# A change to a kernel

A Trainium2 kernel in Tile for eight cores. Each change is traced through the code before it is run; then its result is given, and at the end why.

## The inputs

From the reference program:

~~~python
kernel_name = 'mk_adaln_d1_jaxref_r4_254cea'
~~~

The reference program's inputs, by name, type and shape, before any split over the cores:

~~~text
L0_attn_x: bfloat16 [4, 2048, 256]
L0_attn_qkv_w: bfloat16 [256, 768]
L0_attn_qkv_b: bfloat16 [768]
L0_attn_out_w: bfloat16 [256, 256]
L0_attn_out_b: bfloat16 [256]
L0_ffn_gate_w: bfloat16 [16, 256]
L0_ffn_gate_bias: bfloat16 [16]
L0_ffn_w1: bfloat16 [16, 192, 256]
L0_ffn_w2: bfloat16 [16, 256, 192]
L0_ffn_w3: bfloat16 [16, 192, 256]
L0_ffn_ws1: bfloat16 [192, 256]
L0_ffn_ws2: bfloat16 [256, 192]
L0_ffn_ws3: bfloat16 [192, 256]
L0_c: bfloat16 [4, 256]
L0_wmod: bfloat16 [256, 1536]
~~~

## The kernel

This version passes the check below.

~~~python
import numpy as np
import ml_dtypes
from concourse import mybir
import concourse.bass as bass
BF = mybir.dt.bfloat16
F32 = mybir.dt.float32
I32 = mybir.dt.int32
ACT = mybir.ActivationFunctionType
OP = mybir.AluOpType
AX = mybir.AxisListType
B, T, D = 4, 2048, 256
H, HD = 16, 16
E, I = 16, 192
NCH = 4
MT = 26
FREE = 256
def input_shard_spec():
    ab = ("core_a", "core_b")
    return {"L0_attn_x": (ab, None, None), "L0_c": (ab, None)}
def _tables():
    bf = ml_dtypes.bfloat16
    inv = 1.0 / 10000.0 ** (np.arange(0, HD, 2, dtype=np.float32) / HD)
    fr = np.arange(T, dtype=np.float32)[:, None] * inv[None, :].astype(np.float32)
    rope = np.concatenate([np.sin(fr), np.cos(fr)], -1).astype(np.float32)
    S = rope[:, 0::2].T
    C = rope[:, 1::2].T
    C16 = np.concatenate([C, C], 0)
    S16 = np.concatenate([S, S], 0)
    tab = np.zeros((2, 128, 2, T), np.float32)
    mask = np.zeros((2, 128, 64), np.float32)
    for par in range(2):
        perm = np.concatenate(
            [np.concatenate([t * 128 + par * 64 + np.arange(64), t * 128 + (1 - par) * 64 + np.arange(64)]) for t in range(16)]
        )
        tab[par, :, 0] = np.tile(C16[:, perm], (8, 1))
        tab[par, :, 1] = np.tile(S16[:, perm], (8, 1))
        p = np.arange(64)
        mask[par, :64] = (p[:, None] <= p[None, :]).astype(np.float32)
        mask[par, 64:] = float(par)
    p = np.arange(128)
    cols = np.stack(
        [(p // 16) % 2 == 0, (p // 16) % 2 == 1, p % 32 == 16, p % 32 == 0], 1
    ).astype(np.float32)
    misc = np.zeros((128, 136), np.float32)
    misc[:, :128] = np.eye(128)
    misc[:, 128:136] = (p[:, None] // 16) == np.arange(8)[None, :]
    return tab.astype(bf), mask.astype(bf), cols, misc.astype(bf), np.eye(128, dtype=np.float32)
def kernel(tc, ins, outs):
    nc = tc.nc
    out = outs[0]
    x = ins["L0_attn_x"]
    tab, mask, cols, misc, ident32 = _tables()
    tab_d = nc.inline_tensor(tab, name="ropetab")
    mask_d = nc.inline_tensor(mask, name="masktab")
    cols_d = nc.inline_tensor(cols, name="colstab")
    misc_d = nc.inline_tensor(misc, name="misctab")
    id32_d = nc.inline_tensor(ident32, name="ident32tab")
    idx16 = np.zeros((128, 2, 16), np.int32)
    idx16[:] = 15 - np.arange(16)[None, None, :]
    idx4 = np.zeros((128, 8), np.int32)
    idx4[:] = 3 - (np.arange(8) % 4)[None, :]
    idx_d = nc.inline_tensor(np.concatenate([idx16.reshape(128, 32), idx4], 1), name="idxtab")
    comb_d = [nc.dram_tensor(f"comb_dram{c}", [E, 256], BF) for c in range(NCH)]
    from contextlib import ExitStack
    with ExitStack() as st:
        const = st.enter_context(tc.sbuf_pool(name="const", bufs=1))
        wk = st.enter_context(tc.sbuf_pool(name="wk", bufs=2))
        pp = st.enter_context(tc.sbuf_pool(name="pp", bufs=4))
        rp = st.enter_context(tc.sbuf_pool(name="rp", bufs=8))
        ps_s = st.enter_context(tc.psum_pool(name="ps_s", bufs=2))
        ps_a = st.enter_context(tc.psum_pool(name="ps_a", bufs=1))
        ps_y = st.enter_context(tc.psum_pool(name="ps_y", bufs=1))
        ps_g = st.enter_context(tc.psum_pool(name="ps_g", bufs=2))
        def gu(shape, dt, name):
            return ps_g.tile(shape, dt, name=name, tag="gu")
        pid = nc.sync.partition_id()
        par = nc.sync.snap(pid % 2)
        opar = nc.sync.snap(1 - par)
        def raw(shape, name):
            return rp.tile(shape, BF, name=name, tag="raw")
        xt = [raw([128, 4, D], f"xt{c}") for c in range(NCH)]
        xv = x[:, :, :].rearrange("b (t two i) d -> (b two) i t d", two=2, i=64)
        c_col = const.tile([128, 2], BF, name="c_col")
        nc.scalar.dma_start(out=c_col[:], in_=ins["L0_c"][0, :].rearrange("(k p) -> p k", p=128))
        wqkv = [raw([128, 768], f"wqkv{k}") for k in range(2)]
        wmod = const.tile([128, 2, 1536], BF, name="wmod")
        nc.sync.dma_start(out=xt[0][0:64], in_=xv[bass.ds(par, 1), :, 0:4, :])
        nc.sync.dma_start(out=xt[0][64:128], in_=xv[bass.ds(opar, 1), :, 0:4, :])
        nc.scalar.dma_start(out=wmod[:], in_=ins["L0_wmod"][:, :].rearrange("(k p) n -> p k n", p=128))
        for k in range(2):
            nc.scalar.dma_start(out=wqkv[k][:], in_=ins["L0_attn_qkv_w"][128 * k : 128 * k + 128, :])
        miscs = const.tile([128, 136], BF, name="miscs")
        nc.gpsimd.dma_start(out=miscs[:], in_=misc_d[:, :])
        identb = miscs[:, 0:128]
        colc = const.tile([128, 4], F32, name="colc")
        nc.gpsimd.dma_start(out=colc[:], in_=cols_d[:, :])
        brow = const.tile([1, 768], BF, name="brow")
        nc.gpsimd.dma_start(out=brow[:], in_=ins["L0_attn_qkv_b"][:].rearrange("(o n) -> o n", o=1))
        rtab = const.tile([128, 2, T], BF, name="rtab")
        tv = tab_d[:, :, :, :]
        nc.sync.dma_start(out=rtab[:, :, 0:512], in_=tv[bass.ds(par, 1), :, :, 0:512])
        for c in range(1, NCH):
            nc.sync.dma_start(out=xt[c][0:64], in_=xv[bass.ds(par, 1), :, 4 * c : 4 * c + 4, :])
            nc.sync.dma_start(out=xt[c][64:128], in_=xv[bass.ds(opar, 1), :, 4 * c : 4 * c + 4, :])
        maskt = const.tile([128, 64], BF, name="maskt")
        nc.sync.dma_start(out=maskt[:], in_=mask_d[:, :, :][bass.ds(par, 1), :, :])
        nc.sync.dma_start(out=rtab[:, :, 512:], in_=tv[bass.ds(par, 1), :, :, 512:])
        xo = const.tile([128, 8, D], BF, name="xo")
        xo_v = x[:, :, :].rearrange("b (cq tt two i) d -> (b two) tt i cq d", two=2, i=64, tt=2)
        for tt in range(2):
            nc.sync.dma_start(out=xo[64 * tt : 64 * tt + 64], in_=xo_v[bass.ds(par, 1), tt, :, :, :])
        wo_raw = const.tile([128, 2, D], BF, name="wo_raw")
        nc.gpsimd.dma_start(out=wo_raw[:], in_=ins["L0_attn_out_w"][:, :].rearrange("(k p) n -> p k n", p=128))
        obrow = const.tile([1, D], BF, name="obrow")
        nc.gpsimd.dma_start(out=obrow[:], in_=ins["L0_attn_out_b"][:].rearrange("(o n) -> o n", o=1))
        gw_raw = const.tile([16, D], BF, name="gw_raw")
        nc.gpsimd.dma_start(out=gw_raw[:], in_=ins["L0_ffn_gate_w"][:, :])
        gb16 = const.tile([128, E], BF, name="gb16")
        nc.gpsimd.dma_start(out=gb16[:], in_=ins["L0_ffn_gate_bias"][:].rearrange("(o n) -> o n", o=1).broadcast_to([128, E]))
        id32 = const.tile([128, 128], F32, name="id32")
        nc.gpsimd.dma_start(out=id32[:], in_=id32_d[:, :])
        idxt = const.tile([128, 40], I32, name="idxt")
        nc.gpsimd.dma_start(out=idxt[:], in_=idx_d[:, :])
        KE = const.tile([128, 2, T], BF, name="KE")
        KO = const.tile([128, 2, T], BF, name="KO")
        QE = const.tile([128, 2, 1024], BF, name="QE")
        QO = const.tile([128, 2, 1024], BF, name="QO")
        V = const.tile([128, 16, H, 17], BF, name="V")
        w1T = const.tile([128, 2, MT * 128], BF, name="w1T")
        w3T = const.tile([128, 2, MT * 128], BF, name="w3T")
        w2T = const.tile([128, MT, D], BF, name="w2T")
        nc.gpsimd.memset(V[:, :, :, 16:17], 1.0)
        ones1 = const.tile([1, 128], BF, name="ones1")
        nc.vector.memset(ones1[:], 1.0)
        mhalf = const.tile([128, 16], F32, name="mhalf")
        nc.gpsimd.memset(mhalf[:], -0.5)
        ctan = const.tile([128, 2], F32, name="ctan")
        nc.scalar.activation(ctan[:], c_col[:], ACT.Tanh, scale=0.5)
        csil = const.tile([128, 2], BF, name="csil")
        chalf = const.tile([128, 2], F32, name="chalf")
        nc.vector.tensor_scalar(out=chalf[:], in0=c_col[:], scalar1=0.5, scalar2=None, op0=OP.mult)
        nc.vector.scalar_tensor_tensor(out=csil[:], in0=ctan[:], scalar=1.0, in1=chalf[:], op0=OP.add, op1=OP.mult)
        csb = const.tile([128, 2, 128], BF, name="csb")
        nc.vector.tensor_copy(out=csb[:], in_=csil[:].unsqueeze(2).broadcast_to([128, 2, 128]))
        mps = gu([128, 12], F32, "mps")
        for j in range(12):
            for k in range(2):
                nc.tensor.matmul(mps[:, j : j + 1], lhsT=wmod[:, k, 128 * j : 128 * j + 128], rhs=csil[:, k : k + 1], start=(k == 0), stop=(k == 1))
        modc = const.tile([128, 12], F32, name="modc")
        nc.vector.tensor_copy(out=modc[:], in_=mps[:])
        opc = const.tile([128, 12], F32, name="opc")
        nc.vector.tensor_scalar(out=opc[:], in0=modc[:], scalar1=1.0, scalar2=None, op0=OP.add)
        sab = const.tile([128, 2], BF, name="sab")
        nc.vector.tensor_copy(out=sab[:], in_=modc[:, 0:2])
        Wp = [raw([128, 4, 256], f"Wp{k}") for k in range(2)]
        bp = const.tile([1, 4, 256], BF, name="bp")
        engs = [nc.vector, nc.scalar]
        def perm(dst, src, eng_i):
            s = src.rearrange("p (h j two) -> p h two j", h=H, two=2)
            da = dst[:, 0, :].rearrange("p (h two j) -> p h two j", h=H, two=2)
            db = dst[:, 1, :].rearrange("p (h two j) -> p h two j", h=H, two=2)
            if eng_i == 0:
                nc.vector.tensor_copy(out=da, in_=s)
                nc.vector.tensor_scalar(out=db[:, :, 0, :], in0=s[:, :, 1, :], scalar1=-1.0, scalar2=None, op0=OP.mult)
                nc.vector.tensor_copy(out=db[:, :, 1, :], in_=s[:, :, 0, :])
            else:
                nc.scalar.copy(da, s)
                nc.scalar.mul(db[:, :, 0, :], s[:, :, 1, :], -1.0)
                nc.scalar.copy(db[:, :, 1, :], s[:, :, 0, :])
        for k in range(2):
            for qk in range(2):
                perm(Wp[k][:, 2 * qk : 2 * qk + 2, :], wqkv[k][:, 256 * qk : 256 * qk + 256], k)
        for qk in range(2):
            perm(bp[:, 2 * qk : 2 * qk + 2, :], brow[:, 256 * qk : 256 * qk + 256], qk)
        bps = gu([128, 10], F32, "bps")
        for j in range(10):
            for k in range(2):
                lw = Wp[k][:, j // 2, 128 * (j % 2) : 128 * (j % 2) + 128] if j < 8 else wqkv[k][:, 512 + 128 * (j - 8) : 640 + 128 * (j - 8)]
                nc.tensor.matmul(bps[:, j : j + 1], lhsT=lw, rhs=sab[:, k : k + 1], start=(k == 0), stop=False)
            lb = bp[:, j // 2, 128 * (j % 2) : 128 * (j % 2) + 128] if j < 8 else brow[:, 512 + 128 * (j - 8) : 640 + 128 * (j - 8)]
            nc.tensor.matmul(bps[:, j : j + 1], lhsT=lb, rhs=ones1[:, 0:1], start=False, stop=True)
        bcol = const.tile([128, 10], F32, name="bcol")
        nc.vector.tensor_copy(out=bcol[:], in_=bps[:])
        bvb = const.tile([128, 2], BF, name="bvb")
        nc.vector.tensor_copy(out=bvb[:], in_=bcol[:, 8:10])
        Ws = const.tile([128, 2, 4, 256], BF, name="Ws")
        Wv = const.tile([128, 2, 256], BF, name="Wv")
        for k in range(2):
            nc.vector.tensor_scalar(out=Ws[:, k], in0=Wp[k][:], scalar1=opc[:, 2 + k : 3 + k], scalar2=None, op0=OP.mult)
            nc.vector.tensor_scalar(out=Wv[:, k], in0=wqkv[k][:, 512:768], scalar1=opc[:, 2 + k : 3 + k], scalar2=None, op0=OP.mult)
        eps5 = 1e-5
        def proj(c):
            xn = wk.tile([128, 4, D], BF, name="xn")
            mv = wk.tile([128, 4, 2], F32, name="mv")
            for t in range(4):
                s6 = wk.tile([128, 6], F32, name="s6")
                nc.vector.bn_stats(out=s6[:], in_=xt[c][:, t, :])
                nc.vector.bn_aggr(out=mv[:, t, :], in_=s6[:])
            ve = wk.tile([128, 4], F32, name="ve")
            nc.vector.tensor_scalar(out=ve[:], in0=mv[:, :, 1], scalar1=eps5, scalar2=None, op0=OP.add)
            rs = wk.tile([128, 4], F32, name="rs")
            nc.gpsimd.tensor_tensor(out=rs[:], in0=ve[:], in1=mhalf[:, 0:4], op=OP.pow)
            yield
            for t in range(4):
                nc.vector.tensor_scalar(out=xn[:, t, :], in0=xt[c][:, t, :], scalar1=mv[:, t, 0:1], scalar2=rs[:, t : t + 1], op0=OP.subtract, op1=OP.mult)
            yield
            tp = gu([128, 2, 4, 128], BF, "tp")
            for t in range(4):
                for k in range(2):
                    nc.tensor.transpose(tp[:, k, t, :], xn[:, t, 128 * k : 128 * k + 128], identb)
            cs = slice(512 * c, 512 * c + 512)
            xnT = wk.tile([128, 2, 4, 128], BF, name="xnT")
            nc.vector.tensor_copy(out=xnT[:], in_=tp[:])
            yield
            own = xnT
            rto = rtab[:, :, cs].rearrange("p s (t f) -> p s t f", t=4)
            for g in range(2):
                q1 = gu([128, 2, 4, 64], F32, "q1")
                for ab in range(2):
                    for k in range(2):
                        nc.tensor.matmul(q1[:, ab], lhsT=Ws[:, k, ab, 128 * g : 128 * g + 128], rhs=own[:, k, :, 0:64], start=(k == 0), stop=(k == 1))
                ta = wk.tile([128, 2, 256], BF, name="ta_q")
                for ab in range(2):
                    nc.vector.scalar_tensor_tensor(
                        out=ta[:, ab].rearrange("p (t f) -> p t f", t=4), in0=q1[:, ab], scalar=bcol[:, 2 * ab + g : 2 * ab + g + 1],
                        in1=rto[:, ab, :, 0:64], op0=OP.add, op1=OP.mult)
                qs = wk.tile([128, 256], BF, name="qs")
                nc.vector.tensor_tensor(out=qs[:], in0=ta[:, 0], in1=ta[:, 1], op=OP.add)
                nc.vector.tensor_scalar(out=QE[:, g, 256 * c : 256 * c + 256], in0=qs[:], scalar1=colc[:, 0:1], scalar2=None, op0=OP.mult)
                nc.vector.tensor_scalar(out=QO[:, g, 256 * c : 256 * c + 256], in0=qs[:], scalar1=colc[:, 1:2], scalar2=None, op0=OP.mult)
                yield
                ta = wk.tile([128, 2, 512], BF, name="ta_k")
                for ab in range(2):
                    k1 = gu([128, 512], F32, "k1")
                    for k in range(2):
                        nc.tensor.matmul(k1[:], lhsT=Ws[:, k, 2 + ab, 128 * g : 128 * g + 128], rhs=xnT[:, k].rearrange("p t f -> p (t f)"), start=(k == 0), stop=(k == 1))
                    nc.vector.scalar_tensor_tensor(
                        out=ta[:, ab], in0=k1[:], scalar=bcol[:, 4 + 2 * ab + g : 5 + 2 * ab + g], in1=rtab[:, ab, cs], op0=OP.add, op1=OP.mult)
                    yield
                ks = wk.tile([128, 512], BF, name="ks")
                nc.vector.tensor_tensor(out=ks[:], in0=ta[:, 0], in1=ta[:, 1], op=OP.add)
                nc.vector.tensor_scalar(out=KE[:, g, cs], in0=ks[:], scalar1=colc[:, 0:1], scalar2=colc[:, 2:3], op0=OP.mult, op1=OP.add)
                nc.vector.tensor_scalar(out=KO[:, g, cs], in0=ks[:], scalar1=colc[:, 1:2], scalar2=colc[:, 3:4], op0=OP.mult, op1=OP.add)
                yield
            for t2 in range(2):
                vp = gu([128, 2, 256], F32, "vp")
                for t in range(2):
                    tt = 4 * c + 2 * t2 + t
                    for k in range(2):
                        nc.tensor.matmul(vp[:, t], lhsT=xnT[:, k, 2 * t2 + t, :], rhs=Wv[:, k, :], start=(k == 0), stop=(k == 1))
                    nc.vector.tensor_copy(out=V[:, tt, :, 0:16], in_=vp[:, t].rearrange("p (h d) -> p h d", h=H))
                yield
        gab = const.tile([128, 2, D], F32, name="gab")
        Wo = const.tile([128, 2, D], BF, name="Wo")
        obg = const.tile([1, D], BF, name="obg")
        gwT = const.tile([128, 2, E], F32, name="gwT")
        def wprep_small():
            gp = gu([128, 2, D], F32, "gp")
            for j, off in ((0, 512), (1, 1280)):
                for k in range(2):
                    nc.tensor.matmul(gp[:, j], lhsT=csb[:, k, :], rhs=wmod[:, k, off : off + 256], start=(k == 0), stop=(k == 1))
            sg = wk.tile([128, 2, D], F32, name="sg", tag="yg")
            ag = wk.tile([128, 2, D], F32, name="ag", tag="yg")
            nc.vector.tensor_scalar(out=sg[:], in0=gp[:], scalar1=0.0, scalar2=2.0, op0=OP.is_ge, op1=OP.mult)
            nc.vector.tensor_scalar(out=sg[:], in0=sg[:], scalar1=-1.0, scalar2=None, op0=OP.add)
            nc.vector.tensor_tensor(out=ag[:], in0=sg[:], in1=gp[:], op=OP.mult)
            nc.vector.scalar_tensor_tensor(out=gab[:], in0=ag[:], scalar=0.25, in1=sg[:], op0=OP.max, op1=OP.mult)
            nc.vector.tensor_tensor(out=Wo[:], in0=wo_raw[:], in1=gab[:, 0:1, :].broadcast_to([128, 2, D]), op=OP.mult)
            yield
            op = gu([1, D], F32, "op")
            for k in range(2):
                nc.tensor.matmul(op[:], lhsT=bvb[:, k : k + 1], rhs=wo_raw[:, k, :], start=(k == 0), stop=False)
            nc.tensor.matmul(op[:], lhsT=ones1[:, 0:1], rhs=obrow[:], start=False, stop=True)
            nc.vector.tensor_tensor(out=obg[:], in0=op[:], in1=gab[0:1, 0, :], op=OP.mult)
            gt = gu([128, 2, E], BF, "gt")
            for k in range(2):
                nc.tensor.transpose(gt[:, k, :], gw_raw[:, 128 * k : 128 * k + 128], miscs[0:16, 0:16])
            nc.vector.tensor_copy(out=gwT[:], in_=gt[:])
            yield
        groups = [(0, 6), (6, 6), (12, 6), (18, 6), (24, 2)]
        def load_rows(w, ws, m0, n, name):
            r = raw([128, 6, D], name)
            if m0 < 24:
                nc.gpsimd.dma_start(out=r[:], in_=ins[w][:, :, :].flatten_outer_dims()[128 * m0 : 128 * (m0 + n), :].rearrange("(m p) h -> p m h", p=128))
            else:
                nc.gpsimd.memset(r[64:128, 1, :], 0.0)
                nc.gpsimd.dma_start(out=r[:, 0, :], in_=ins[ws][0:128, :])
                nc.gpsimd.dma_start(out=r[0:64, 1, :], in_=ins[ws][128:192, :])
            return r
        def load_cols(m0, n, name):
            r = raw([128, 2, 768], name)
            if m0 < 24:
                e0 = m0 * 128 // I
                for k in range(2):
                    nc.gpsimd.dma_start(
                        out=r[:, k, :].rearrange("p (e i) -> p e i", i=I),
                        in_=ins["L0_ffn_w2"][e0 : e0 + 4, 128 * k : 128 * k + 128, :].rearrange("e p i -> p e i"))
            else:
                nc.gpsimd.memset(r[:, :, I:256], 0.0)
                for k in range(2):
                    nc.gpsimd.dma_start(out=r[:, k, 0:I], in_=ins["L0_ffn_ws2"][128 * k : 128 * k + 128, :])
            return r
        def wprep():
            for m0, n in groups:
                r1 = load_rows("L0_ffn_w1", "L0_ffn_ws1", m0, n, "r1")
                r3 = load_rows("L0_ffn_w3", "L0_ffn_ws3", m0, n, "r3")
                r2 = load_cols(m0, n, "r2")
                for h in range(0, n, 3):
                    hn = min(3, n - h)
                    for dst, r in ((w1T, r1), (w3T, r3)):
                        tp = gu([128, 2, 3, 128], BF, "tp")
                        for i in range(hn):
                            for k in range(2):
                                nc.tensor.transpose(tp[:, k, i, :], r[:, h + i, 128 * k : 128 * k + 128], identb)
                        nc.vector.tensor_copy(out=dst[:, :, 128 * (m0 + h) : 128 * (m0 + h + hn)].rearrange("p k (i f) -> p k i f", i=hn), in_=tp[:, :, 0:hn, :])
                        yield
                    tp = gu([128, 3, 2, 128], BF, "tp")
                    for i in range(hn):
                        for k in range(2):
                            nc.tensor.transpose(tp[:, i, k, :], r2[:, k, 128 * (h + i) : 128 * (h + i) + 128], identb)
                    src = tp[:, 0:hn].rearrange("p i k f -> p i (k f)")
                    if m0 < 24:
                        nc.vector.tensor_copy(out=w2T[:, m0 + h : m0 + h + hn, :], in_=src)
                    else:
                        nc.vector.tensor_scalar(out=w2T[:, m0 + h : m0 + h + hn, :], in0=src, scalar1=0.5, scalar2=None, op0=OP.mult)
                    yield
        attn_t = {}
        def attn_units(c):
            units = []
            for g in range(2):
                for par_h, KX, QX in ((0, KE, QE), (1, KO, QO)):
                    for r0 in (0, 2):
                        hs = [(r0, 2 * r0 + par_h), (r0 + 1, 2 * (r0 + 1) + par_h)]
                        first = par_h == 0 and r0 == 0
                        last = par_h == 1 and r0 == 2
                        for kt in range(0, 4 * c, 2):
                            units.append((g, KX, QX, hs, "full", kt, first and kt == 0, False))
                        units.append((g, KX, QX, hs, "d02", 4 * c, first and c == 0, False))
                        units.append((g, KX, QX, hs, "d13", 4 * c, False, last))
            return units
        def emit_S(c, u):
            g, KX, QX, hs, kind, kt, _, _ = u
            s = ps_s.tile([128, 2, 512], F32, name="st", tag="st")
            q0 = 256 * c
            if kind == "full":
                segs = [(kt, 0, 0, 256), (kt + 1, 256, 0, 256)]
            elif kind == "d02":
                segs = [(kt, 0, 0, 256), (kt + 2, 256, 128, 128)]
            else:
                segs = [(kt + 1, 0, 64, 192), (kt + 3, 192, 192, 64)]
            for k, o, q, n in segs:
                for i, (r, _) in enumerate(hs):
                    nc.tensor.matmul(
                        s[:, i, o : o + n], lhsT=KX[32 * r : 32 * r + 32, g, 128 * k : 128 * k + 128],
                        rhs=QX[32 * r : 32 * r + 32, g, q0 + q : q0 + q + n], start=True, stop=True, skip_group_check=True)
            return s
        def emit_exp(c, u, s):
            kind = u[4]
            if kind == "full":
                p = pp.tile([128, 2, 512], BF, name="pt", tag="pt")
                nc.scalar.activation(p[:], s[:], ACT.Exp, scale=0.25)
            elif kind == "d02":
                p = pp.tile([128, 2, 512], BF, name="pt", tag="pt")
                nc.scalar.activation(p[:, :, 0:384], s[:, :, 0:384], ACT.Exp, scale=0.25)
                m = p[:, :, 0:384].rearrange("p h (a b) -> p h a b", a=3)[:, :, 0:3:2, 0:64]
                nc.vector.tensor_tensor(out=m, in0=m, in1=maskt[:].unsqueeze(1).unsqueeze(1).broadcast_to([128, 2, 2, 64]), op=OP.mult)
            else:
                p = pp.tile([128, 2, 512], BF, name="pt", tag="pt")
                nc.scalar.activation(p[:, :, 0:256], s[:, :, 0:256], ACT.Exp, scale=0.25)
                m = p[:, :, 0:256].rearrange("p h (a b) -> p h a b", a=4)[:, :, 0:4:3, :]
                nc.vector.tensor_tensor(out=m, in0=m, in1=maskt[:].unsqueeze(1).unsqueeze(1).broadcast_to([128, 2, 2, 64]), op=OP.mult)
            return p
        acc_t = {}
        def emit_AV(c, u, p):
            g, KX, QX, hs, kind, kt, first, last = u
            if first:
                acc_t[0] = ps_a.tile([128, 2, 8, 17], F32, name="acc", tag="acc")
            acc = acc_t[0]
            if kind == "full":
                ops = [(kt + j, qb, 0, 256 * j + 128 * qb) for j in range(2) for qb in range(2)]
            elif kind == "d02":
                ops = [(kt, 0, 0, 0), (kt, 1, 0, 128), (kt + 2, 1, 0, 256)]
            else:
                ops = [(kt + 1, 0, 64, 0), (kt + 1, 1, 0, 64), (kt + 3, 1, 64, 192)]
            nops = len(ops) * 2
            n = 0
            for i, (_, hh) in enumerate(hs):
                for t, qb, p0, o in ops:
                    nc.tensor.matmul(
                        acc[p0:128, qb, hh, :], lhsT=p[:, i, o : o + 128 - p0], rhs=V[:, t, 8 * g + hh, :],
                        start=(first and n == 0), stop=(last and n == nops - 1), skip_group_check=True)
                    n += 1
            if last:
                if g == 0:
                    attn_t[c] = wk.tile([128, 2, D], BF, name="attn")
                rec = wk.tile([128, 2, 8], F32, name="rec")
                nc.vector.reciprocal(out=rec[:], in_=acc[:, :, :, 16])
                nc.vector.tensor_tensor(
                    out=attn_t[c][:, :, 128 * g : 128 * g + 128].rearrange("p q (h d) -> p q h d", h=8), in0=acc[:, :, :, 0:16],
                    in1=rec[:].unsqueeze(3).broadcast_to([128, 2, 8, 16]), op=OP.mult)
        x1_t, h2T_t, cb_t = {}, {}, {}
        mt = lambda name, shape=[128, 32], dt=F32: wk.tile(shape, dt, name=name)
        def post(c):
            at = attn_t[c]
            aT = wk.tile([128, 2, 2, 128], BF, name="aT")
            tp = gu([128, 2, 2, 128], BF, "tp")
            for k in range(2):
                for qb in range(2):
                    nc.tensor.transpose(tp[:, k, qb, :], at[:, qb, 128 * k : 128 * k + 128], identb)
            nc.vector.tensor_copy(out=aT[:], in_=tp[:])
            yield
            pj = gu([128, 2, D], F32, "pj")
            for qb in range(2):
                for k in range(2):
                    nc.tensor.matmul(pj[:, qb], lhsT=aT[:, k, qb, :], rhs=Wo[:, k, :], start=(k == 0), stop=False)
                nc.tensor.matmul(pj[:, qb], lhsT=ones1[:], rhs=obg[:], start=False, stop=True)
            x1 = wk.tile([128, 2, D], F32, name="x1", bufs=3)
            x1_t[c] = x1
            nc.vector.tensor_tensor(out=x1[:], in0=pj[:], in1=xo[:, 2 * c : 2 * c + 2, :], op=OP.add)
            mv = mt("mv2", [128, 2, 2])
            for qb in range(2):
                s6 = mt("s62", [128, 6])
                nc.vector.bn_stats(out=s6[:], in_=x1[:, qb, :])
                nc.vector.bn_aggr(out=mv[:, qb, :], in_=s6[:])
            ve = mt("ve2", [128, 2])
            nc.vector.tensor_scalar(out=ve[:], in0=mv[:, :, 1], scalar1=eps5, scalar2=None, op0=OP.add)
            rs = mt("rs2", [128, 2])
            nc.gpsimd.tensor_tensor(out=rs[:], in0=ve[:], in1=mhalf[:, 0:2], op=OP.pow)
            yield
            h2 = wk.tile([128, 2, D], F32, name="h2", bufs=1)
            for qb in range(2):
                nc.vector.tensor_scalar(out=h2[:, qb, :], in0=x1[:, qb, :], scalar1=mv[:, qb, 0:1], scalar2=rs[:, qb : qb + 1], op0=OP.subtract, op1=OP.mult)
            yield
            tf = gu([128, 2, 2, 128], F32, "tf")
            for k in range(2):
                for qb in range(2):
                    nc.tensor.transpose(tf[:, k, qb, :], h2[:, qb, 128 * k : 128 * k + 128], id32[:])
            h2f = wk.tile([128, 2, 256], F32, name="h2f", bufs=1)
            h2T = wk.tile([128, 2, 256], BF, name="h2T", bufs=3)
            h2T_t[c] = h2T
            for k in range(2):
                nc.vector.tensor_scalar(
                    out=h2f[:, k, :], in0=tf[:, k].rearrange("p a b -> p (a b)"), scalar1=opc[:, 8 + k : 9 + k], scalar2=modc[:, 6 + k : 7 + k], op0=OP.mult, op1=OP.add)
            nc.vector.tensor_copy(out=h2T[:], in_=h2f[:])
            yield
            lg = gu([128, 2, E], F32, "lg")
            for qb in range(2):
                for k in range(2):
                    nc.tensor.matmul(lg[:, qb], lhsT=h2f[:, k, 128 * qb : 128 * qb + 128], rhs=gwT[:, k, :], start=(k == 0), stop=(k == 1))
            th = mt("th", [128, 2, E])
            nc.scalar.activation(th[:], lg[:], ACT.Tanh, scale=0.5)
            yield
            v = nc.vector
            sc = mt("sc", [128, 2, E])
            v.tensor_scalar(out=sc[:], in0=th[:], scalar1=0.5, scalar2=0.5, op0=OP.mult, op1=OP.add)
            sb = mt("sb", [128, 8, 4])
            v.tensor_tensor(out=sb[:].rearrange("p (q a) b -> p q (a b)", q=2), in0=sc[:], in1=gb16[:].unsqueeze(1).broadcast_to([128, 2, E]), op=OP.add)
            def keyed(src, n, bits, code, name):
                k1 = mt(name + "k1", [128, n], I32)
                v.tensor_scalar(out=k1[:], in0=src.bitcast(I32), scalar1=31, scalar2=bits, op0=OP.arith_shift_right, op1=OP.bitwise_and)
                v.tensor_tensor(out=k1[:], in0=k1[:], in1=code, op=OP.bitwise_xor)
                k2 = mt(name + "k2", [128, n], I32)
                v.tensor_scalar(out=k2[:], in0=src.bitcast(I32), scalar1=-1 - bits, scalar2=None, op0=OP.bitwise_and)
                k3 = mt(name + "k3", [128, n], I32)
                v.tensor_tensor(out=k3[:], in0=k2[:], in1=k1[:], op=OP.bitwise_or)
                return k3[:].bitcast(F32)
            sbp = sb[:].rearrange("p g (a b) -> p g a b", b=2)
            mx = mt("mx", [128, 8, 2])
            sm = mt("sm", [128, 8, 2])
            v.tensor_tensor(out=mx[:], in0=sbp[:, :, :, 0], in1=sbp[:, :, :, 1], op=OP.max)
            v.tensor_tensor(out=sm[:], in0=sbp[:, :, :, 0], in1=sbp[:, :, :, 1], op=OP.add)
            t1 = mt("t1", [128, 8])
            t2 = mt("t2", [128, 8])
            gs = mt("gs", [128, 8])
            v.tensor_tensor(out=t1[:], in0=mx[:, :, 0], in1=mx[:, :, 1], op=OP.add)
            v.tensor_tensor(out=t2[:], in0=sm[:, :, 0], in1=sm[:, :, 1], op=OP.max)
            v.tensor_tensor(out=gs[:], in0=t1[:], in1=t2[:], op=OP.max)
            gk = keyed(gs[:], 8, 3, idxt[:, 32:40], "g").rearrange("p (q a b) -> p q a b", q=2, a=2)
            gmx = mt("gmx", [128, 2, 2])
            gmn = mt("gmn", [128, 2, 2])
            v.tensor_tensor(out=gmx[:], in0=gk[:, :, :, 0], in1=gk[:, :, :, 1], op=OP.max)
            v.tensor_tensor(out=gmn[:], in0=gk[:, :, :, 0], in1=gk[:, :, :, 1], op=OP.min)
            u1 = mt("u1", [128, 2])
            u2 = mt("u2", [128, 2])
            v.tensor_tensor(out=u1[:], in0=gmx[:, :, 0], in1=gmx[:, :, 1], op=OP.min)
            v.tensor_tensor(out=u2[:], in0=gmn[:, :, 0], in1=gmn[:, :, 1], op=OP.max)
            sec = mt("sec", [128, 2])
            v.tensor_tensor(out=sec[:], in0=u1[:], in1=u2[:], op=OP.max)
            em = mt("em", [128, 8])
            v.tensor_tensor(out=em[:].rearrange("p (q a) -> p q a", q=2), in0=gk.rearrange("p q a b -> p q (a b)"), in1=sec[:].unsqueeze(2).broadcast_to([128, 2, 4]), op=OP.is_ge)
            pen = mt("pen", [128, 8])
            v.tensor_scalar(out=pen[:], in0=em[:], scalar1=-1.0, scalar2=1e30, op0=OP.add, op1=OP.mult)
            yield
            ek = keyed(sb[:].rearrange("p g e -> p (g e)"), 32, 15, idxt[:, 0:32], "e").rearrange("p (g e) -> p g e", e=4)
            mm = mt("mm", [128, 8, 4])
            v.tensor_tensor(out=mm[:], in0=ek, in1=em[:].unsqueeze(2).broadcast_to([128, 8, 4]), op=OP.mult)
            v.tensor_tensor(out=mm[:], in0=mm[:], in1=pen[:].unsqueeze(2).broadcast_to([128, 8, 4]), op=OP.add)
            m8 = mt("m8", [128, 2, 8])
            mmq = mm[:].rearrange("p (q a) e -> p q (a e)", q=2)
            for qb in range(2):
                v.max(out=m8[:, qb, :], in_=mmq[:, qb, :])
            sl = mt("sl", [128, 2, E])
            v.tensor_tensor(out=sl[:], in0=mmq, in1=m8[:, :, 3:4].broadcast_to([128, 2, E]), op=OP.is_ge)
            v.tensor_tensor(out=sl[:], in0=sl[:], in1=sc[:], op=OP.mult)
            ws = mt("wsum", [128, 2])
            v.tensor_reduce(out=ws[:], in_=sl[:], axis=AX.X, op=OP.add)
            v.tensor_scalar(out=ws[:], in0=ws[:], scalar1=1e-20, scalar2=None, op0=OP.add)
            wr = mt("wr", [128, 2])
            v.reciprocal(out=wr[:], in_=ws[:])
            cm = wk.tile([128, 2, E], BF, name="cm")
            for qb in range(2):
                v.tensor_scalar(out=cm[:, qb, :], in0=sl[:, qb, :], scalar1=wr[:, qb : qb + 1], scalar2=1.25, op0=OP.mult, op1=OP.mult)
            yield
            ct = gu([16, 2, 128], BF, "ct")
            for qb in range(2):
                nc.tensor.transpose(ct[:, qb, :], cm[:, qb, :], identb)
            cT = wk.tile([16, 256], BF, name="cT")
            nc.vector.tensor_copy(out=cT[:].rearrange("p (q f) -> p q f", q=2), in_=ct[:])
            nc.sync.dma_start(out=comb_d[c][:, :], in_=cT[:])
            cv = comb_d[c][:, :].rearrange("(j two) (o f) -> two o j f", two=2, o=1)
            cb_t[c] = []
            for j0 in range(0, 8, 2):
                cb = raw([128, 6, 256], "cb")
                cb_t[c].append(cb)
                cbv = cb[:].rearrange("p (j m) f -> p m j f", m=3)
                js = slice(j0, j0 + 2)
                nc.sync.dma_start(out=cbv[:, 0], in_=cv[0][:, js].broadcast_to([128, 2, 256]))
                nc.sync.dma_start(out=cbv[0:64, 1], in_=cv[0][:, js].broadcast_to([64, 2, 256]))
                nc.sync.dma_start(out=cbv[64:128, 1], in_=cv[1][:, js].broadcast_to([64, 2, 256]))
                nc.sync.dma_start(out=cbv[:, 2], in_=cv[1][:, js].broadcast_to([128, 2, 256]))
            yield
        order = [24, 25] + list(range(24))
        def moe(c):
            h2T = h2T_t[c]
            y = ps_y.tile([128, 2, D], F32, name="y", tag="y")
            for n, m in enumerate(order):
                b = gu([128, 2, 256], F32, "gub")
                for j, w in ((0, w1T), (1, w3T)):
                    for k in range(2):
                        nc.tensor.matmul(b[:, j], lhsT=w[:, k, 128 * m : 128 * m + 128], rhs=h2T[:, k, :], start=(k == 0), stop=(k == 1))
                t = wk.tile([128, 256], F32, name="tm", bufs=3)
                nc.scalar.activation(t[:], b[:, 0], ACT.Tanh, scale=0.5)
                a = wk.tile([128, 256], BF, name="am", bufs=3)
                nc.vector.scalar_tensor_tensor(out=a[:], in0=t[:], scalar=1.0, in1=b[:, 0], op0=OP.add, op1=OP.mult)
                hh = wk.tile([128, 256], BF, name="hm", bufs=3)
                nc.vector.tensor_tensor(out=hh[:], in0=a[:], in1=b[:, 1], op=OP.mult)
                if m < 24:
                    h3 = wk.tile([128, 256], BF, name="hc", bufs=3)
                    nc.vector.tensor_tensor(out=h3[:], in0=hh[:], in1=cb_t[c][m // 6][:, m % 6, :], op=OP.mult)
                else:
                    h3 = hh
                for qb in range(2):
                    nc.tensor.matmul(y[:, qb], lhsT=h3[:, 128 * qb : 128 * qb + 128], rhs=w2T[:, m, :],
                                     start=(n == 0 and qb == 0), stop=(n == MT - 1 and qb == 1), skip_group_check=True)
                yield
            yg = wk.tile([128, 2, D], F32, name="yg")
            nc.vector.tensor_tensor(out=yg[:], in0=y[:], in1=gab[:, 1:2, :].broadcast_to([128, 2, D]), op=OP.mult)
            mine = wk.tile([128, 2, D], BF, name="mine", bufs=2)
            nc.vector.tensor_tensor(out=mine[:], in0=yg[:], in1=x1_t[c][:], op=OP.add)
            every = wk.tile([128, 8, 2, D], BF, name="every", bufs=1)
            with tc.collective(replica_groups=[list(range(8))], shared_outs=[every[:]], sems=1) as cc:
                inc = cc.remote_dma_broadcast_einops(every[:], mine[:], remote_sem=cc.sems[0], repeat="R p q f -> S p R q f")
                cc.wait_inc(cc.sems[0], inc, acquire=[every[:]])
            for r in range(8):
                ov = out[r // 2].rearrange("(cq tt two i) d -> two tt i cq d", two=2, i=64, tt=2)
                for tt in range(2):
                    nc.sync.dma_start(out=ov[r % 2, tt, :, 2 * c : 2 * c + 2, :], in_=every[64 * tt : 64 * tt + 64, r, :, :])
            yield
        def drain(gens):
            for g in gens:
                for _ in g:
                    pass
        def chain(gens):
            for g in gens:
                yield from g
        def attention(c, bgs, nbg):
            units = attn_units(c)
            n = len(units)
            bg = chain(bgs)
            done = 0.0
            S = {0: emit_S(c, units[0])}
            P = {}
            for i in range(n):
                if i + 1 < n:
                    S[i + 1] = emit_S(c, units[i + 1])
                P[i] = emit_exp(c, units[i], S.pop(i))
                if i >= 1:
                    emit_AV(c, units[i - 1], P.pop(i - 1))
                while done < (i + 1) * nbg / n:
                    next(bg, None)
                    done += 1
            emit_AV(c, units[n - 1], P.pop(n - 1))
            for _ in bg:
                pass
        drain([proj(0)])
        attention(0, [proj(1)], 14)
        attention(1, [proj(2), wprep_small(), wprep(), post(0)], 14 + 2 + 21 + 8)
        attention(2, [proj(3), post(1), moe(0)], 14 + 8 + 27)
        attention(3, [post(2), moe(1), moe(2)], 8 + 54)
        drain([post(3), moe(3)])
~~~

## The check

Each version is built for the chip and then run in the instruction-level simulator with its race detector on. The run must end, and the outputs must be finite and agree with the reference within bounds. A version can fail by a data race, a semaphore race, a deadlock, NaN or inf, wrong values, a read of memory that it has not written, or a refusal by the build. The simulator fills memory that was never written with NaN and refuses most reads of bytes that still belong to an earlier tile. Tile gives a tile its slot at its first write; tiles of one tag take their slots in the order in which the code first writes them, while other ready work may be reordered; a deadlock over slots is found when the kernel is built.

## Change 1, to the kernel above

~~~diff
--- before.py
+++ after.py
@@ -27,6 +27,7 @@
     C16 = np.concatenate([C, C], 0)
     S16 = np.concatenate([S, S], 0)
     tab = np.zeros((2, 128, 2, T), np.float32)
+    big = 3.0e38
     mask = np.zeros((2, 128, 64), np.float32)
     for par in range(2):
         perm = np.concatenate(
@@ -35,8 +36,8 @@
         tab[par, :, 0] = np.tile(C16[:, perm], (8, 1))
         tab[par, :, 1] = np.tile(S16[:, perm], (8, 1))
         p = np.arange(64)
-        mask[par, :64] = (p[:, None] <= p[None, :]).astype(np.float32)
-        mask[par, 64:] = float(par)
+        mask[par, :64] = big * (p[:, None] <= p[None, :])
+        mask[par, 64:] = big * par
     p = np.arange(128)
     cols = np.stack(
         [(p // 16) % 2 == 0, (p // 16) % 2 == 1, p % 32 == 16, p % 32 == 0], 1
@@ -363,12 +364,12 @@
                 p = pp.tile([128, 2, 512], BF, name="pt", tag="pt")
                 nc.scalar.activation(p[:, :, 0:384], s[:, :, 0:384], ACT.Exp, scale=0.25)
                 m = p[:, :, 0:384].rearrange("p h (a b) -> p h a b", a=3)[:, :, 0:3:2, 0:64]
-                nc.vector.tensor_tensor(out=m, in0=m, in1=maskt[:].unsqueeze(1).unsqueeze(1).broadcast_to([128, 2, 2, 64]), op=OP.mult)
+                nc.vector.tensor_tensor(out=m, in0=m, in1=maskt[:].unsqueeze(1).unsqueeze(1).broadcast_to([128, 2, 2, 64]), op=OP.min)
             else:
                 p = pp.tile([128, 2, 512], BF, name="pt", tag="pt")
                 nc.scalar.activation(p[:, :, 0:256], s[:, :, 0:256], ACT.Exp, scale=0.25)
                 m = p[:, :, 0:256].rearrange("p h (a b) -> p h a b", a=4)[:, :, 0:4:3, :]
-                nc.vector.tensor_tensor(out=m, in0=m, in1=maskt[:].unsqueeze(1).unsqueeze(1).broadcast_to([128, 2, 2, 64]), op=OP.mult)
+                nc.vector.tensor_tensor(out=m, in0=m, in1=maskt[:].unsqueeze(1).unsqueeze(1).broadcast_to([128, 2, 2, 64]), op=OP.min)
             return p
         acc_t = {}
         def emit_AV(c, u, p):
@@ -532,26 +533,35 @@
         order = [24, 25] + list(range(24))
         def moe(c):
             h2T = h2T_t[c]
-            y = ps_y.tile([128, 2, D], F32, name="y", tag="y")
-            for n, m in enumerate(order):
-                b = gu([128, 2, 256], F32, "gub")
-                for j, w in ((0, w1T), (1, w3T)):
-                    for k in range(2):
-                        nc.tensor.matmul(b[:, j], lhsT=w[:, k, 128 * m : 128 * m + 128], rhs=h2T[:, k, :], start=(k == 0), stop=(k == 1))
-                t = wk.tile([128, 256], F32, name="tm", bufs=3)
-                nc.scalar.activation(t[:], b[:, 0], ACT.Tanh, scale=0.5)
-                a = wk.tile([128, 256], BF, name="am", bufs=3)
-                nc.vector.scalar_tensor_tensor(out=a[:], in0=t[:], scalar=1.0, in1=b[:, 0], op0=OP.add, op1=OP.mult)
-                hh = wk.tile([128, 256], BF, name="hm", bufs=3)
-                nc.vector.tensor_tensor(out=hh[:], in0=a[:], in1=b[:, 1], op=OP.mult)
-                if m < 24:
-                    h3 = wk.tile([128, 256], BF, name="hc", bufs=3)
-                    nc.vector.tensor_tensor(out=h3[:], in0=hh[:], in1=cb_t[c][m // 6][:, m % 6, :], op=OP.mult)
-                else:
-                    h3 = hh
-                for qb in range(2):
-                    nc.tensor.matmul(y[:, qb], lhsT=h3[:, 128 * qb : 128 * qb + 128], rhs=w2T[:, m, :],
-                                     start=(n == 0 and qb == 0), stop=(n == MT - 1 and qb == 1), skip_group_check=True)
+            y = None
+            B, H3 = {}, {}
+            for n in range(MT + 2):
+                if n < MT:
+                    m = order[n]
+                    b = gu([128, 2, 256], F32, "gub")
+                    for j, w in ((0, w1T), (1, w3T)):
+                        for k in range(2):
+                            nc.tensor.matmul(b[:, j], lhsT=w[:, k, 128 * m : 128 * m + 128], rhs=h2T[:, k, :], start=(k == 0), stop=(k == 1))
+                    t = wk.tile([128, 256], F32, name="tm", bufs=3)
+                    nc.scalar.activation(t[:], b[:, 0], ACT.Tanh, scale=0.5)
+                    a = wk.tile([128, 256], BF, name="am", bufs=2)
+                    nc.vector.scalar_tensor_tensor(out=a[:], in0=t[:], scalar=1.0, in1=b[:, 0], op0=OP.add, op1=OP.mult)
+                    h3 = wk.tile([128, 256], BF, name="hc", bufs=4)
+                    if m < 24:
+                        hh = wk.tile([128, 256], BF, name="hm", bufs=3)
+                        nc.vector.tensor_tensor(out=hh[:], in0=a[:], in1=b[:, 1], op=OP.mult)
+                        nc.gpsimd.tensor_tensor(out=h3[:], in0=hh[:], in1=cb_t[c][m // 6][:, m % 6, :], op=OP.mult)
+                    else:
+                        nc.vector.tensor_tensor(out=h3[:], in0=a[:], in1=b[:, 1], op=OP.mult)
+                    H3[n] = h3
+                if n >= 2:
+                    m = order[n - 2]
+                    if y is None:
+                        y = ps_y.tile([128, 2, D], F32, name="y", tag="y")
+                    h3 = H3.pop(n - 2)
+                    for qb in range(2):
+                        nc.tensor.matmul(y[:, qb], lhsT=h3[:, 128 * qb : 128 * qb + 128], rhs=w2T[:, m, :],
+                                         start=(n == 2 and qb == 0), stop=(n == MT + 1 and qb == 1), skip_group_check=True)
                 yield
             yg = wk.tile([128, 2, D], F32, name="yg")
             nc.vector.tensor_tensor(out=yg[:], in0=y[:], in1=gab[:, 1:2, :].broadcast_to([128, 2, D]), op=OP.mult)
@@ -573,28 +583,52 @@
         def chain(gens):
             for g in gens:
                 yield from g
-        def attention(c, bgs, nbg):
-            units = attn_units(c)
-            n = len(units)
-            bg = chain(bgs)
-            done = 0.0
-            S = {0: emit_S(c, units[0])}
+        class Stream:
+            def __init__(self, gens, start, end, steps):
+                self.g, self.start, self.end, self.steps, self.done = chain(gens), start, end, steps, 0
+            def run(self, i):
+                if i < self.start:
+                    return
+                want = self.steps if i + 1 >= self.end else self.steps * (i + 1 - self.start) / (self.end - self.start)
+                while self.done < want:
+                    self.done += 1
+                    next(self.g, None)
+                if i + 1 >= self.end:
+                    for _ in self.g:
+                        pass
+        drain([proj(0)])
+        units = []
+        base = []
+        for c in range(NCH):
+            base.append(len(units))
+            units += [(c,) + u for u in attn_units(c)]
+        n = len(units)
+        nu = [16, 32, 48, 64]
+        NP, NM = 14, MT + 3
+        streams = [
+            Stream([proj(1), wprep_small()], 0, base[1] - 2, NP + 2),
+            Stream([proj(2), wprep()], base[1], base[2] - 2, NP + 21),
+            Stream([post(0)], base[1] + 4, base[2] - 2, 8),
+            Stream([proj(3)], base[2], base[2] + 24, NP),
+            Stream([post(1)], base[2] + 4, base[2] + 20, 8),
+            Stream([moe(0)], base[2] + 8, base[3], NM),
+            Stream([post(2)], base[3] + 4, base[3] + 24, 8),
+            Stream([moe(1), moe(2)], base[3], n, 2 * NM),
+        ]
+        with tc.manual_schedule(engines={mybir.EngineType.PE}):
+            S = {0: emit_S(0, units[0][1:])}
             P = {}
             for i in range(n):
+                c, u = units[i][0], units[i][1:]
+                P[i] = emit_exp(c, u, S.pop(i))
+                late = i >= 1 and units[i - 1][7]
+                if i >= 1 and not late:
+                    emit_AV(units[i - 1][0], units[i - 1][1:], P.pop(i - 1))
                 if i + 1 < n:
-                    S[i + 1] = emit_S(c, units[i + 1])
-                P[i] = emit_exp(c, units[i], S.pop(i))
-                if i >= 1:
-                    emit_AV(c, units[i - 1], P.pop(i - 1))
-                while done < (i + 1) * nbg / n:
-                    next(bg, None)
-                    done += 1
-            emit_AV(c, units[n - 1], P.pop(n - 1))
-            for _ in bg:
-                pass
-        drain([proj(0)])
-        attention(0, [proj(1)], 14)
-        attention(1, [proj(2), wprep_small(), wprep(), post(0)], 14 + 2 + 21 + 8)
-        attention(2, [proj(3), post(1), moe(0)], 14 + 8 + 27)
-        attention(3, [post(2), moe(1), moe(2)], 8 + 54)
+                    S[i + 1] = emit_S(units[i + 1][0], units[i + 1][1:])
+                for st_ in streams:
+                    st_.run(i)
+                if late:
+                    emit_AV(units[i - 1][0], units[i - 1][1:], P.pop(i - 1))
+            emit_AV(units[n - 1][0], units[n - 1][1:], P.pop(n - 1))
         drain([post(3), moe(3)])
~~~

### Trace

1. The hunks in order.
 - `_tables`: `maskt` holds 3.0e38 or 0 instead of 1 or 0.
 - `emit_exp`: two in-place `tensor_tensor` on `pt` go from `OP.mult` to `OP.min`.
 - `moe`: the loop runs MT+2 trips; the `y` matmuls lag by two; `am` goes 3 to 2 buffers and `hc` 3 to 4; the `cb` product moves to `nc.gpsimd`; shared-expert tiles write `hc` directly.
 - Driver: one flat list of units, eight `Stream` objects, PE under `manual_schedule`, and `emit_AV` sometimes placed late. Tags touched by the order: `st`, `pt`, `acc`, `gu`, `raw`, `attn`, `x1`, `h2T`, `y`.

2. Mask values. 3.0e38 is below the largest bf16, about 3.39e38, so the cast stays finite. `p` is an exp and not negative. min(p, 3e38) is p and min(p, 0) is 0, the same as multiplying by 1 and 0. The views and the 64-wide broadcast are unaltered, and both operands are SBUF bf16 on VectorE. Same values.

3. Unit indices. `(c,) + u` shifts fields by one: index 0 is c, 5 kind, 6 kt, 7 first, 8 last. Does `units[i - 1][7]` mean the wrong flag? It is `first`, so the late AV is the one opening a new `acc`, not the closing one. Order is still unit 0, 1, 2: with unit 16 first, AV(16) is emitted at the end of i=17, and AV(17) in i=18. AV(15), which closes the old `acc`, is emitted in i=16. The `start` flag still belongs to the first matmul in that bank. `emit_exp` and `emit_S` receive `[1:]`, so `u[4]` is kind. Order holds.

4. Unit counts. Per c there are 8·(2c+2): 16, 32, 48, 64. So base is 0, 16, 48, 96 and n is 160. Is each projection written before its S?
 - S(16) is emitted at i=15; stream 0 ends at 14 and drains at i=13.
 - S(48) is emitted at i=47; `proj(2)` drains by i=45.
 - S(96) is emitted at i=95; `proj(3)` drains at i=71.
 `NP` is 14 while `proj` yields 3+8+2 = 13, but `run` empties the generator at its end, so the count only sets pace. `wprep` yields 27 and is likewise drained at i=45.

5. Consumers of the streams. `wprep_small` drains at i=13; `post(0)` starts at i=20, and reads `Wo`, `obg`, `gwT` after that. AV(15) is at i=16, so `attn_t[0]` is complete. AV(47) is at i=48, `post(1)` starts at 52; AV(95) at 96, `post(2)` at 100. `moe(0)` starts at 56, after `post(0)` (ended 45) and `wprep`. `moe(1)` starts at 96, `post(1)` ended at 67. `moe(2)` is 29 steps into 58 over 64 units, so it begins about i=128, and `post(2)` ended at 119. `post(3)` follows the last AV. No lookup is early.

6. `raw`, 8 slots, with PE now in program order: can a load wait on a slot whose release lies behind it on PE? Step 8 of `post(0)` comes when 8·(i+1−20)/26 exceeds 7, i=42. By then stream 1 has made 32 steps: 13 of `proj(2)` and 19 of `wprep`, inside group index 3. So the four `cb(0)` tiles come before the loads of group 4. Live then: `xt3`, three tiles of group 3, four `cb`: 8. Group 4 needs three slots, and group 3's transposes precede group 4's on PE, so they release them. `cb(0)` itself needs four slots, left by groups 0 to 2 and the earlier tiles, all read earlier.

7. The same pool later. `cb(1)` appears at i=66 and needs four slots: three from group 4 and `xt3`. `xt3`'s readers are VectorE steps at the start of `proj(3)`, i about 48 to 51, with no later PE work under them. `cb(2)` appears at i=117, after `moe(0)` finished at i=95 and freed `cb(0)`. `cb(3)` follows `moe(1)`. No wait cycle in `raw`.

8. `gu`, two slots. Interleaved streams could block if a generator held a `gu` tile over a yield and its readers needed later PE work. `tp`, `q1`, `k1`, `vp`, `pj`, `tf`, `lg`, `ct`, `gp`, `op`, `gt` and `gub` each have their readers emitted before the next yield, and none of those readers needs later PE work. Closed.

9. `st`, two slots of two banks. S(i+1) needs the slot of S(i−1), whose exp was emitted one trip earlier. AV(i−1) needs exp(i−1), also earlier. With late AV, `pt` holds at most P[i−1] and P[i] of four. Banks are 4+1+1+2 = 8, as before.

10. `attn` (2), `x1` (3), `h2T` (3). `attn(2)` is first written about i=72, with `attn(0)` read by `post(0)` at 20. `attn(3)` comes about 128, `attn(1)` read at 52. `x1(3)` and `h2T(3)` are after `moe(0)`. All releases lie earlier in PE order.

11. `moe` trips. n=0, 1: m=24, 25, `hc` written by VectorE, no `y`. n=2: m=0, product on GpSimd; `y` is allocated and H3[0] is used with m=24 and `start`. n=14: H3[12] with m=order[12]=10. n=26: no new `b`; H3[24]. n=27: H3[25], m=23, `stop` at MT+1 = 27. Every one of 26 products is added once. At n=2 the `start` clears the 2 KiB bank, and qb=1, without `start`, overwrites because its bits are clear; the Trainium skill's PSUM page states this. Yields are 28+1 = 29 = `NM`.

12. `hc` slots: at trip n, n−1 and n−2 are live, then n: three of four. `am` is read only by the next VectorE operation, so two suffice. Bytes: −512 +512, zero.

13. The GpSimd product reads `hh` and `cb` and writes `h3`, all SBUF bf16 of [128, 256]; no PSUM operand, which the Trainium skill's PSUM page forbids GpSimd. `b` is still read by ScalarE and VectorE. Tile orders write of `h3` against the PE read by its tracked dependency. The port shared with VectorE costs time only.

14. The collective on `every`, `comb_d` and the DMAs keep their lines; the `moe` generators run one after another, so `y` and `every` see the same sequence. `manual_schedule` has no definition among the printed lines; the call names an engine set and its body is a consistent PE order.

15. Weighed: the riskiest new arrangement is `raw` at i=42 to 45, with all 8 slots filled under a fixed PE order; it is closed by group 3's transposes standing ahead of group 4's on PE. Values match on both masks and sums. The forecast is a pass, with a remainder of doubt on slot deadlock.

Verdict before the run: it passes the check (chance of passing: 82 in 100).

### Result

The version passed the check.

## Why change 1 passed

A near version read memory that it had not written, or went out of bounds:

~~~text
concourse.bass_interp.WorkerFailure: Worker process crashed during simulation: 1 (exit code 1), 2 (exit code 1), 3 (exit code 1), 4 (exit code 1), 5 (exit code 1), 6 (exit code 1), 7 (exit code 1), 8 (exit code 1)
Worker 1 raised RuntimeError: Attempt to read data for sbuf tensor Wo_281 (id: 51) accessed memory that's uninitialized
(The other workers' errors are in this exception's `raised`, and on stderr.)
~~~

From that version to this one:

~~~diff
--- before.py
+++ after.py
@@ -607,6 +607,6 @@
         NP, NM = 14, MT + 3
         streams = [
-            Stream([proj(1)], 0, base[1] - 2, NP),
-            Stream([proj(2), wprep_small(), wprep()], base[1], base[2] - 2, NP + 2 + 21),
+            Stream([proj(1), wprep_small()], 0, base[1] - 2, NP + 2),
+            Stream([proj(2), wprep()], base[1], base[2] - 2, NP + 21),
             Stream([post(0)], base[1] + 4, base[2] - 2, 8),
             Stream([proj(3)], base[2], base[2] + 24, NP),
~~~

The change could most easily have broken in the order between `wprep_small`, which writes `Wo` and `obg`, and `post(0)`, whose second step multiplies by `Wo[:, k, :]` and `obg[:]`. The old driver chained `wprep_small()` before `post(0)`; separate `Stream` objects keep no such order, only pace.

`Stream([proj(1), wprep_small()], 0, base[1] - 2, NP + 2)` closes it: with `base[1]` 16 the end is 14, so the generator is emptied at i=13. `post(0)` starts at i=20 and reaches its `pj` matmuls at i=23.

The near version had `wprep_small()` behind `proj(2)` in a stream of 37 steps over i=16 to 45. At i=23 that stream has made 10 steps, and `proj(2)` alone yields 13 times; the first step of `wprep_small` comes at i=26. The matmul reading `Wo` is thus written before the line that fills it, and Tile has no earlier write to order it behind. The message names exactly that: `sbuf tensor Wo_281` "accessed memory that's uninitialized". The deciding rule comes from the code and the message: a read needs its writer earlier in code order.

The trace in hindsight. The forecast was right. Step 5 decided it: `wprep_small` drains at i=13 and `post(0)` reads `Wo` and `obg` later, which is what the near version lost.



Recounted: 13 yields in `proj`, 27 in `wprep`, 29 in `moe`, `cb(0)` at i=42 with 32 steps in stream 1, `moe(2)` from i=128, 8 PSUM banks. Step 14 rested on a guess about `manual_schedule`, whose body is not printed. The pass settles the doubts about slot deadlock over `raw` and about that call at build and in the simulator; timing on the chip is not run.

To carry over. When one chain of generators is split into streams that advance by pace, compute for each shared buffer the trip at which its writer runs and the trip of its first reader, since the chain's order no longer holds between streams.
